# A change to a kernel

A Trainium2 kernel in raw Bass. Each change is traced through the code before it is run; then its result is given, and at the end why.

## The inputs

From the reference program:

~~~python
kernel_name = 'mk_xattn_ffn_d1_seqx_r4_10a197'
~~~

The reference program's inputs, by name, type and shape:

~~~text
x: float32 [16, 112, 256]
ctx_1024: float32 [16, 375, 256]
L0_xattn_w_sim: float32 [768]
L0_xattn_b_sim: float32 [1]
L0_xattn_W_qv: float32 [1024, 256]
L0_xattn_b_qv: float32 [256]
L0_ffn_ln1_w: float32 [4, 256]
L0_ffn_ln2_w: float32 [4, 256]
L0_ffn_wq: float32 [4, 256, 1024]
L0_ffn_wk: float32 [4, 256, 256]
L0_ffn_wv: float32 [4, 256, 256]
L0_ffn_wo: float32 [4, 1024, 256]
L0_ffn_wr: float32 [4, 256, 8]
L0_ffn_wg: float32 [4, 8, 256, 512]
L0_ffn_wu: float32 [4, 8, 256, 512]
L0_ffn_wd: float32 [4, 8, 512, 256]
~~~

## The kernel

This version passes the check below. Parts that the changes do not touch are left out, as marked.

~~~python
from contextlib import ExitStack
import concourse.bass as bass
from concourse import mybir
ALU = mybir.AluOpType
ACT = mybir.ActivationFunctionType
AX_X = mybir.AxisListType.X
F32 = mybir.dt.float32
BF16 = mybir.dt.bfloat16
U32 = mybir.dt.uint32
I32 = mybir.dt.int32
B, S, D = 16, 112, 256
CTX = 375
CR = 125
CB = CTX // CR
L, NH, NKV, HD = 4, 16, 4, 64
FF, E, TOPK = 512, 8, 2
# ... lines 17 to 20 left out
NP = B // PB
TN = PB * S
LEAD = 5
# ... lines 24 to 26 left out
PARTS = ((0, 9), (9, 12), (12, 16))
NPART = len(PARTS)
PN = max(z - a for a, z in PARTS)
WHOLE = -(-(PARTS[0][1] * S * TOPK - E * (SLOT - 1)) // SLOT)
NT = B * S * TOPK // SLOT + E - 1
TILES = ((NT + 1) // 2, NT // 2)
FIRST = PARTS[0][1] * S * TOPK // SLOT + E
FIRST2 = PARTS[1][1] * S * TOPK // SLOT + E
IN_TURN = 8
NK = NT - E
MA = PARTS[0][1] * S // SLOT
MORE = [-(-(z - PARTS[0][1]) * S // SLOT) for a, z in PARTS]
HROWS = NT * SLOT
assert NT % 2 == 1 and WHOLE % 2 == 0
DX = D + 4
EPS = 1e-05
# ... lines 43 to 48 stand in the diff
KP = KB * PAD
BLOCKS = [(i, j) for i in range(QB) for j in range(i + 1)]
C_ID, C_H = 0, 128
C_COS = C_H + PN
C_HEAD = C_COS
C_SIN = C_COS + S
C_LOW = C_SIN + S
C_ONE = C_LOW + S
C_E = C_ONE + 128
C_M = C_E + E
C_T = C_M + MA
C_ROWS = C_T + NK
C_CAUSAL = C_ROWS + 2 * S
C_G = C_CAUSAL + 2 * S
C_TRI = C_G + E
C_END = C_TRI + E * E
# ... lines 65 to 95 left out
        self.engine, self.sem, self.base, self.n = engine, sem, base, 0
# ... lines 97 to 100 left out
def xattn_ffn(nc, x, ctx_1024, w_sim, b_sim, W_qv, b_qv, ln1_w, ln2_w, wq, wk, wv, wo, wr, wg, wu, wd, const, out):
    with ExitStack() as stack:
# ... lines 103 to 157 left out
        prob = parena[:, :].rearrange("q (n k) -> q n k", n=NH)
# ... lines 159 to 213 left out
        rsum = sb("rsum", [S, 2, NH])
        rrec = sb("rrec", [S, NH])
# ... lines 216 to 221 left out
        ps = stack.enter_context(nc.psum_tensor("ps", [128, 8, 512], F32))
# ... lines 223 to 243 left out
        p_v, p_qk, p_sc, p_ot, p_wo, p_t2, p_lg, p_t1, p_rt = (sem(n) for n in (
            "p_v", "p_qk", "p_sc", "p_ot", "p_wo", "p_t2", "p_lg", "p_t1", "p_rt"))
        a_v, a_exp, a_ot, a_sq1, a_xn1, a_t1, a_sq2, a_t2, a_rt = (sem(n) for n in (
            "a_v", "a_exp", "a_ot", "a_sq1", "a_xn1", "a_t1", "a_sq2", "a_t2", "a_rt"))
        d_rope, d_max, d_sum, d_turn, d_wo, d_lg, d_x, d_yr, d_oh, d_rt, d_pos, d_te, d_out, d_gate = (sem(n) for n in (
            "d_rope", "d_max", "d_sum", "d_turn", "d_wo", "d_lg", "d_x", "d_yr", "d_oh", "d_rt", "d_pos", "d_te", "d_out", "d_gate"))
        m_tx, m_g, m_u, m_th, m_dn, moe_done = (sem(n) for n in ("m_tx", "m_g", "m_u", "m_th", "m_dn", "moe_done"))
# ... lines 251 to 262 left out
        def bc(ap, axis, shape):
            return ap.unsqueeze(axis).to_broadcast(shape)
# ... lines 265 to 280 left out
        def _(sp):
# ... lines 282 to 326 left out
            def regroup(l, b):
                sp.wait_ge(d_turn, l * 32 + 2 * b + 2)
                sp.wait_ge(p_ot, l * 32 + 2 * b)
# ... lines 330 to 439 left out
        def _(pool):
# ... lines 441 to 455 left out
            def row_factors(b, out):
                pool.wait_ge(var_ready[out], b + 1)
                eps(norm_factors(rstd[out][:, b:b + 1], moments[out][:, b, 1:2], GB))
                pool.tensor_scalar(shift[out][:, b:b + 1], moments[out][:, b, 0:1], rstd[out][:, b:b + 1], -1.0,
                                   ALU.mult, ALU.mult).then_inc(factors_ready[out], 1)
            def product(b):
# ... lines 462 to 464 left out
                pool.tensor_tensor(ehT[:, b % 4, :, :], encT[:, b % 8, :, :], hqT[:, b % 4, :, :], ALU.mult).then_inc(eh_ready, 1)
# ... lines 466 to 469 left out
            def arrange_weights(n, a0=0, a1=4 * KD):
# ... lines 471 to 473 left out
                for piece in range(a0, a1):
# ... lines 475 to 481 left out
                    last = pool.tensor_scalar(dst, src, -SCALE, None, ALU.mult)
# ... lines 483 to 508 left out
            def rows_in(l, b):
                pool.wait_ge(gathered[b % 2], (l - 1) * (16 * TOPK * B // 2) + (b // 2 + 1) * 16 * TOPK)
                row = x_sb[:, b, 0:D]
                for k in range(TOPK):
                    y = y_in[:, b % 2, k, :]
                    eps(pool.tensor_scalar(y, y, wts[:, b, k:k + 1], None, ALU.mult))
                    ins = pool.tensor_tensor(row, row, y, ALU.add)
                    if k == 0:
                        eps(ins)
                ins.then_inc(d_yr, 1)
                pool.wait_ge(d_yr, l * B + b + 1)
                pool.tensor_scalar(row, row, CLIP, -CLIP, ALU.min, ALU.max).then_inc(d_x, 1)
            def attention(l):
                for b in range(B):
                    g, odd = b // 2, b % 2
                    more = g + 1 < NP
                    if l and b + LEAD + 1 < B:
                        if b + LEAD + 1 == PARTS[0][1]:
                            stored(l, NT)
                        gather(l, b + LEAD + 1)
                    if odd and g + 2 < NP:
                        in_factors(l, g + 2)
                    if odd and more:
# ... lines 532 to 541 stand in the diff
                        scatter_first(l, 0, PARTS[0][1])
            def scatter_row(h, b, k):
                pool.indirect_dma_start(
                    out=sorted_x if h == 0 else sorted_x[0:HROWS - WHOLE * SLOT, :],
                    out_offset=bass.IndirectOffsetOnAxis(ap=pos_x[:, b, k:k + 1], axis=0),
                    in_=x_sb[:, b, :], in_offset=None).then_inc(scattered[min(h, 1)], 16)
            def scatter(h, b):
                for k in range(TOPK):
                    scatter_row(h, b, k)
            def scatter_first(l, a, z):
                if a == 0:
                    pool.wait_ge(d_pos, l * NPART + 1)
                    alone(pool)
                for b in range(a, z):
                    scatter(0, b)
            def move_rows(l):
# ... lines 558 to 628 left out
        def _(pe):
# ... lines 630 to 717 left out
            def scores(l, b, p):
# ... lines 719 to 721 left out
                pe.wait_ge(g_rope, l * 32 + g * 4 + 2 * p + 2)
                def out(j):
                    return ps[0:S, score_bank(b, p) + j, 0:GN].rearrange("q (h k) -> q h k", h=4)
                for part, k0, k1 in ((0, 0, 64), (1, 64, S)):
                    for j in range(2):
                        js = slice(64 * j, 64 * j + 64)
                        pe.matmul(out(j)[:, :, k0:k1], causal_b[js, part, :], bc(rows_b[js, part, k0:k1], 1, [64, 4, k1 - k0]),
                                  start=(part == 0), stop=False)
                for i in range(4):
                    for j in range(2):
                        js = slice(64 * j, 64 * j + 64)
                        last = pe.matmul(out(j)[:, i, :], qT[g % 2][js, 4 * p + i, u * S:u * S + S],
                                         keys[g % 2][js, p, u * S:u * S + S], start=False, stop=(i == 3))
                last.then_inc(p_sc, 1)
            def layer(l, last_layer):
# ... lines 737 to 749 stand in the diff
                                out = ps[64 * j:64 * j + 64, weigh_bank(b, p), 0:GN].rearrange("d (h q) -> d h q", h=4)
                                if q0 == 0:
                                    out = out[:, :, 0:96].rearrange("d h (i q) -> d i h q", i=3)
                                    moved = probT[0:S, 0:3, 4 * unit:4 * unit + 4, :]
                                else:
                                    out, moved = out[:, :, 96:S], probT[0:S, 3, 4 * unit:4 * unit + 4, 0:S - 96]
                                last = pe.matmul(out, v_s[:, b % 4, unit * HD:unit * HD + HD], moved, start=True, stop=True)
                        last.then_inc(p_ot, 1)
                def turn_x(b):
                    bank, c = turned_at(b)
                    pe.wait_ge(d_wo, l * B + b + 1)
                    for k in range(KD):
                        last = pe.transpose(ps[:, bank, c + k * S:c + k * S + S],
                                            x_sb[:, b, 0:D].rearrange("p (m k) -> p k m", k=KD)[:, k], ident[0:S, 0:S])
                    last.then_inc(p_t2, 1)
                def route_logits(b):
                    bank, c = logits_at(b)
                    pe.wait_ge(a_t2, l * B + b + 1)
                    if b:
                        pe.wait_ge(d_lg, l * B + b)
                    for k in range(KD):
# ... lines 771 to 783 stand in the diff
                    N = (PARTS[h][1] - PARTS[h][0]) * TOPK
                    out_w = (N + 1) * E
                    hot = oh_b[h][:, :, :].rearrange("p a e -> p (a e)")
                    pe.matmul(ps[0:S, bank, RANKS:RANKS + out_w], ones_b[:, :], hot[:, 0:out_w], start=True, stop=False)
                    for n in range(2, N + 1):
                        pe.matmul(ps[0:S, bank, RANKS + n * E:RANKS + out_w], ones_b[:, :], hot[:, E:E + out_w - n * E],
                                  start=False, stop=False)
                    pe.matmul(ps[0:S, bank, RANKS:RANKS + out_w], low_b[:, :], hot[:, E:E + out_w], start=False, stop=True).then_inc(p_rt, 1)
                wr_l = wr_s[:, bass.ds(l, 1), :, :].rearrange("p a k e -> p (a k) e")
                def turn_tile(T, u, n, bank=5, at=0):
                    if isinstance(T, int) and WHOLE <= T < WHOLE + 2:
                        pe.wait_ge(ld_late[u], (l + 1) * 16)
                    else:
                        late_one = 0 if isinstance(T, int) and T < WHOLE else 1
                        pe.wait_ge(ld_xe[u], (l * (TILES[u] - 1) - late_one) * 16 + n * 16)
# ... lines 799 to 854 left out
                    if 0 <= m < LOADS:
                        heads_of(n, 0, m, 7)
                def iteration(b):
                    g, odd = b // 2, b % 2
                    more = g + 1 < NP
                    if b:
                        pe.wait_ge(a_exp, l * 32 + (2 if b == 1 else 2 * b - 1))
                        scores(l, b, 0)
                        if b > 1:
                            pe.wait_ge(a_exp, l * 32 + 2 * b)
                        if b == RANK_STEP + 1:
                            pe.wait_ge(d_rt, l * NPART + 1)
                        if b == MID_STEP + 1:
                            pe.wait_ge(d_rt, l * NPART + 2)
                        scores(l, b, 1)
# ... lines 870 to 875 stand in the diff
                        pe.wait_ge(a_v, l * NP + g + 1)
                        heads_of(l, g + 1, 1, 5)
                    if more and odd:
                        pe.wait_ge(d_rope, l * 40 + (g + 1) * LOADS + 2)
                        heads_of(l, g + 1, 3, 5)
                        pe.wait_ge(d_rope, l * 40 + (g + 1) * LOADS + 3)
                        heads_of(l, g + 1, 4, 4)
# ... lines 883 to 889 stand in the diff
                        out_project(b - 2, 1)
                    if more and not odd:
                        pe.wait_ge(d_rope, l * 40 + (g + 1) * LOADS + 1)
                        heads_of(l, g + 1, 2, 4)
                    if more and odd:
                        pe.wait_ge(d_rope, l * 40 + (g + 1) * LOADS + 4)
                        values(l, g + 1, 5)
# ... lines 897 to 904 stand in the diff
                            norm_turn(l, g + 2, k, 4, k * TN)
                    if b == 1:
                        pe.wait_ge(moe_done, l + 1)
                    if b:
                        weigh(b - 1)
                    if b == RANK_STEP or b == MID_STEP:
                        pe.wait_ge(a_exp, l * 32 + 2 * b + 2)
                        count_rows(0 if b == RANK_STEP else 1, 3)
                def tile(T, u, n, early=False, end=False, count=False, routed=False):
                    e = expert_of(T)
                    pe.wait_ge(m_xT, l * NT + T + 1)
                    pe.wait_ge(m_h, l * NT + T - 1)
                    up(T, u, e, wg_s, 2 * u, m_g)
                    if routed:
                        turn_x(B - 1)
# ... lines 920 to 935 left out
                    if early and end:
                        pe.wait_ge(m_h, l * NT + NT - 1)
                        scores(l + 1, 0, 0)
                    if isinstance(T, int) and T <= EARLY:
                        down(T - 1, 1 - u, None, expert_of(T - 1))
                    elif not (isinstance(T, int) and T == EARLY + 1):
                        down(T - 2, u, n - 1 - u - EARLY // 2, expert_of(T - 2))
                def pair(i):
                    tile(i * 2, 0, i + 1)
                    tile(i * 2 + 1, 1, i + 2)
                for b in range(B):
                    iteration(b)
                pe.wait_ge(ld_mw, (l + 1) * 16 * 3 * E)
                pe.wait_ge(d_te, l * 2 + 1)
                e0, e1 = expert_of(0), expert_of(1)
# ... lines 951 to 959 stand in the diff
                weigh(B - 1)
                turn_hidden(0)
                up(1, 1, e1, wu_s, 3, m_u)
                turn_x(B - 2)
                pe.wait_ge(a_ot, l * 32 + 2 * B - 1)
                turn_tile(2, 0, 2)
                route_logits(B - 2)
                for p in range(2):
                    out_project(B - 1, p)
                down(0, 0, None, e0)
                tile(2, 0, 2, routed=True)
                tile(3, 1, 3, count=True)
                for i in range(2, WHOLE // 2):
                    pair(i)
                pe.wait_ge(d_te, l * 2 + 2)
                alone(pe)
                pair(WHOLE // 2)
                with pe.Fori(WHOLE // 2 + 1, AHEAD // 2) as i:
                    pair(i)
                for T in range(AHEAD, NT):
                    tile(T, T % 2, (T + 1) // 2 + 1, early=not last_layer, end=(T == NT - 1))
                turn_hidden(NT - 1)
                down(NT - 2, 1, HID, expert_of(NT - 2))
# ... lines 983 to 1032 left out
        def _(act):
# ... lines 1034 to 1091 left out
                scale = ln1T[:, l, k:k + 1] if isinstance(l, int) else ln1T[:, bass.ds(l, 1), k]
                act.activation(xnT[:, g % 2, k, :], ps[:, bank, at:at + TN], ACT.Copy, scale=scale).then_inc(a_t1, 1)
            def copy_values(l, g, bank):
                act.wait_ge(p_v, l * NP + g + 1)
                c = g % 2 * 2
                act.activation(v_s[:, c:c + 2, :], ps[0:S, bank, :].rearrange("p (u n) -> p u n", u=2), ACT.Copy).then_inc(a_v, 1)
            def exponents(l, b, p, n0=0, n1=8):
                act.wait_ge(d_max, l * 32 + 2 * b + p + 1)
                for n in range(8 * p + n0, 8 * p + n1):
                    bank, h = n // 4 + score_bank(b, p) - 2 * p, n % 4
                    last = act.activation(prob[0:S, n, 0:S], ps[0:S, bank, h * S:h * S + S], ACT.Exp, bias=nmax[:, b % 2, n:n + 1], scale=-1.0, accum_out=rsum[:, b % 2, n:n + 1])
                if n1 == 8:
                    last.then_inc(a_exp, 1)
            def scale_probs(l, b):
                act.wait_ge(d_sum, l * B + b + 1)
                for n in range(8, NH):
# ... lines 1108 to 1115 stand in the diff
                    if b:
                        act.wait_ge(a_sq2, l * B + b)
                    act.activation(xsq[1], x_sb[:, b, 0:D], ACT.Square, scale=1.0 / 16,
                                   accum_out=ms2[:, b:b + 1]).then_inc(a_sq2, 1)
                def copy_out(b):
                    bank, c = turned_at(b)
                    act.wait_ge(p_t2, l * B + b + 1)
                    if b:
                        act.wait_ge(p_lg, l * B + b)
                    for k in range(KD):
                        last = act.activation(x2T[:, k, :], ps[:, bank, c + k * S:c + k * S + S], ACT.Copy,
                                              scale=ln2T[:, bass.ds(l, 1), k])
                    last.then_inc(a_t2, 1)
                def gate_exponents(h):
                    act.wait_ge(d_gate, l * NPART + h + 1)
                    n = PARTS[h][1] - PARTS[h][0]
# ... lines 1132 to 1142 left out
                    if not (isinstance(T, int) and T == 0):
                        act.wait_ge(m_h, l * NT + T)
                    act.activation(th, ps[:, 2 * u, :], ACT.Tanh, scale=er[:, u, 0:1]).then_inc(m_tanh, 1)
                def copy_hidden(T):
                    act.wait_ge(m_th, l * (EARLY + 1) + min(T, EARLY) + 1)
                    if T:
                        act.wait_ge(m_dn, l * NT + (T if T < EARLY else T - 1))
                    act.activation(hidT if T < EARLY else hidT_last, ps[:, 4, :].rearrange("p (c t) -> p c t", c=4),
                                   ACT.Copy).then_inc(m_hT, 1)
                def iteration(b):
                    g, odd = b // 2, b % 2
                    if b > 1:
                        copy_outputs(b - 2, 0)
                        copy_outputs(b - 2, 1)
                    if b + LEAD - 1 < B:
# ... lines 1158 to 1163 stand in the diff
                    if odd and g + 2 < NP:
                        norm_in(l, g + 2)
# ... lines 1166 to 1173 stand in the diff
                    if b == B - 1:
                        act.wait_ge(m_tx, l * NT + 2)
                        copy_tile(0, 0, 5)
                        copy_tile(1, 1, 5, KD * SLOT)
                    if b > 1:
                        square_out(b - 2)
                    if b == RANK_STEP + 1:
                        gate_exponents(0)
                    if b == MID_STEP + 1:
                        gate_exponents(1)
                def early(T, place):
                    n, at = l + 1, T - AHEAD
                    if place == 0:
                        if at == 2:
                            square_in(n, 1)
# ... lines 1189 to 1206 left out
                def tile(T, u, routed=False, ahead=False, end=False):
                    tanh(T, u)
                    if routed:
                        copy_out(B - 1)
                    if isinstance(T, int) and T <= EARLY:
                        copy_hidden(T - 1)
                    if routed:
                        square_out(B - 1)
                    if ahead:
                        early(T, 0)
                    if not end:
                        copy_tile(T + 1, 1 - u)
                    if ahead:
                        early(T, 1)
                for b in range(B):
                    iteration(b)
                copy_outputs(B - 2, 0)
# ... lines 1224 to 1229 stand in the diff
                copy_hidden(0)
                copy_out(B - 2)
                square_out(B - 2)
                copy_tile(2, 0)
                tile(2, 0, routed=True)
                tile(3, 1)
                gate_exponents(2)
                for T in range(4, EARLY + 2):
                    tile(T, T % 2)
                with act.Fori(EARLY // 2 + 1, AHEAD // 2) as i:
                    tile(i * 2, 0)
                    tile(i * 2 + 1, 1)
                for T in range(AHEAD, NT):
                    tile(T, T % 2, ahead=not last_layer, end=(T == NT - 1))
                copy_hidden(NT - 1)
# ... lines 1245 to 1304 left out
        def _(dve):
# ... lines 1306 to 1318 left out
            def row_max(b):
                dve.wait_ge(sim_done, b + 1)
                step(dve.tensor_reduce(row_top[:, b:b + 1], ps[0:S, 3, 0:CTX], AX_X, ALU.max))
                dve.tensor_scalar(row_neg[:, b:b + 1], row_top[:, b:b + 1], -1.0, None, ALU.mult).then_inc(max_ready, 1)
                dve.scalar_tensor_tensor(out=simmax[:, b:b + 1], in0=row_top[:, b:b + 1], scalar=bsim[:, :],
                                         in1=simrow[:, b:b + 1], op0=ALU.add, op1=ALU.add).then_inc(max_ready, 1)
            def scale_batt(m):
                dve.wait_ge(bt_exp, m + 1)
                step(dve.reciprocal(batt_rec[:, m:m + 1], batt_sum[:, m:m + 1]))
                dve.tensor_scalar(batt_row, batt_row, batt_rec[:, m:m + 1], None, ALU.mult).then_inc(bt_row, 1)
            def mix_weights(b):
# ... lines 1330 to 1335 left out
                for k in range(KD):
                    last = dve.scalar_tensor_tensor(out=wmix[:, b % 2, k, :], in0=wqv[:, 6 + k, :], scalar=hcT[:, b, k:k + 1],
                                                    in1=wqv[:, k, :], op0=ALU.mult, op1=ALU.add)
                last.then_inc(wm_ready, 1)
            def reciprocals(b):
                dve.wait_ge(exp_done, b + 1)
                dve.reciprocal(row_rec[:, b:b + 1], row_sum[:, b:b + 1]).then_inc(rec_ready, 1)
            def row_weights(b):
# ... lines 1344 to 1346 left out
                step(dve.scalar_tensor_tensor(out=scratch, in0=enc[:, b, :], scalar=1.0, in1=w1row, op0=ALU.mult, op1=ALU.mult,
                                              accum_out=simrow[:, b:b + 1]))
            def weigh_rows(b):
                dve.wait_ge(encT_ready, b + 1)
                for k in range(KD):
                    last = dve.tensor_scalar(e3T[:, k, :], encT[:, b % 8, k, :], wsT[:, 2, k:k + 1],
                                             wsT[:, 1, k:k + 1], ALU.mult, ALU.add)
                last.then_inc(e3_ready, 1)
            def batt_max(m):
# ... lines 1356 to 1359 left out
                dve.tensor_scalar(batt_neg[:, m:m + 1], batt_top[:, m:m + 1], -1.0, None, ALU.mult).then_inc(bt_top, 1)
# ... lines 1361 to 1366 left out
            def combine(step, l, b):
# ... lines 1368 to 1374 left out
                step(dve.scalar_tensor_tensor(out=row, in0=rows[0], scalar=wts[:, b, 0:1], in1=row, op0=ALU.mult, op1=ALU.add))
                dve.scalar_tensor_tensor(out=row, in0=rows[1], scalar=wts[:, b, 1:2], in1=row,
                                         op0=ALU.mult, op1=ALU.add).then_inc(d_yr, 1)
                dve.wait_ge(d_yr, l * B + b + 1)
            def rows_in(step, l, b):
                combine(step, l, b)
                dve.tensor_scalar(x_sb[:, b, 0:D], x_sb[:, b, 0:D], CLIP, -CLIP, ALU.min, ALU.max).then_inc(d_x, 1)
            def rotate(step, l, g, m, bank, between=None):
                dve.wait_ge(p_qk, l * 40 + g * LOADS + m + 1)
                out_c = k_flat[g % 2] if m == 0 else q_flat[g % 2][:, (m - 1) * GN:m * GN]
                def tokens(t):
                    return t.rearrange("p (b t) -> p b t", b=GB)
                if m == 0 and not (isinstance(l, int) and l == 0 and g == 0):
                    dve.wait_ge(g_rope, l * 32 + g * 4)
                if m == 2:
                    dve.wait_ge(d_rope, l * 40 + g * LOADS + 1)
                if m > 2:
                    dve.wait_ge(g_rope, l * 32 + g * 4 + m - 2)
                alone(dve)
                dve.stream_shuffle(rope[m % 2][:, :], ps[:, bank, 0:GN], [(i + 16) % 32 for i in range(32)]).then_inc(step.sem, 1)
                step.n += 1
                dve.tensor_tensor(tokens(out_c), tokens(ps[:, bank, 0:GN]), bc(cst[:, C_COS:C_COS + S], 1, [128, GB, S]), ALU.mult)
                dve.wait_ge(step.sem, step.base + step.n)
                ins = dve.tensor_tensor(tokens(rope[m % 2][:, :]), tokens(rope[m % 2][:, :]),
                                        bc(cst[:, C_SIN:C_SIN + S], 1, [128, GB, S]), ALU.mult)
                if m == 0:
                    if between and g > 1:
                        ins.then_inc(step.sem, 1)
                        step.n += 1
                        between(2 * g - 3)
                        dve.wait_ge(step.sem, step.base + step.n)
                    else:
                        step(ins)
                    ins = dve.tensor_tensor(out_c, out_c, rope[0][:, :], ALU.add)
                ins.then_inc(d_rope, 1)
            def maxima(step, l, b, p):
                dve.wait_ge(p_sc, l * 32 + 2 * b + p + 1)
                hs = slice(8 * p, 8 * p + 8)
                dve.tensor_reduce(nmax[:, b % 2, hs].rearrange("p (n h) -> p n h", n=2), heads(b, p), AX_X, ALU.min).then_inc(d_max, 1)
            def layer(l, last_layer):
                step = Steps(dve, dv, DVE_LEAD + (DVE_FIRST + (l - 1) * DVE_LAYER if l else 0))
# ... lines 1416 to 1426 stand in the diff
                    if b:
                        dve.wait_ge(ld_pt, (l * B + b - 1 + p) * 16 * len(BLOCKS))
                    elif l:
                        for u in range(2):
                            dve.wait_ge(st_ye[u], l * 16 * TILES[u] + 16)
                    else:
                        for u in range(2):
                            dve.wait_ge(st_ye[u], 16)
                    hs = slice(8 * p, 8 * p + 8)
                    dve.transpose(turned[:, 2 if p else b % 2, :, :, :],
                                  prob[:, hs, :].rearrange("q n (j k) -> q j n k", j=KB)).then_inc(d_turn, 1)
                def add_attention(b):
                    dve.wait_ge(p_wo, l * B + b + 1)
                    bank, c = out_at(b)
                    step(dve.tensor_tensor(x_sb[:, b, 0:D], ps[0:S, bank, c:c + D], x_sb[:, b, 0:D], ALU.add))
                    dve.tensor_scalar(x_sb[:, b, 0:D], x_sb[:, b, 0:D], CLIP, -CLIP, ALU.min, ALU.max).then_inc(d_wo, 1)
# ... lines 1443 to 1457 left out
                def choose(h):
                    b0, b1 = PARTS[h]
                    n, N, hs = b1 - b0, (b1 - b0) * TOPK, slice(b0, b1)
                    hot = hot_all[:, 0:N * E].rearrange("p (a e) -> p a e", e=E)
                    idxf = idxf_all[:, 0:N]
                    step(dve.tensor_copy(idxf.rearrange("p (b k) -> p b k", k=TOPK), idx[:, hs, 0:TOPK]))
                    step(dve.tensor_tensor(hot, bc(idxf, 2, [S, N, E]), bc(cst[0:S, C_E:C_E + E], 1, [S, N, E]), ALU.is_equal))
                    step(dve.tensor_copy(oh_b[h][:, 1:N + 1, :], hot))
                    dve.sem_inc(d_oh, 1)
                def factors(h):
                    b0, b1 = PARTS[h]
                    n, hs = b1 - b0, slice(b0, b1)
                    dve.wait_ge(g_r2, l * NPART + h + 1)
                    dve.tensor_tensor(gate[:, 0, 0:n], top[:, hs, 1], top[:, hs, 0], ALU.subtract)
                    dve.tensor_copy(x_sb[:, hs, D], r2[:, 0:n])
                    step(dve.tensor_scalar(x_sb[:, hs, D + 1], r2[:, 0:n], 0.5, None, ALU.mult))
                    step(dve.tensor_tensor(x_sb[:, hs, D + 2], r2[:, 0:n], x_sb[:, hs, D + 1], ALU.mult))
                    dve.tensor_tensor(gate[:, 0, 0:n], gate[:, 0, 0:n], r2[:, 0:n], ALU.mult).then_inc(d_gate, 1)
                def running(out, values):
                    step(dve.tensor_tensor(tri[:, :, :], bc(values, 1, [S, E, E]),
                                           cst[0:S, C_TRI:C_END].rearrange("p (a e) -> p a e", e=E), ALU.mult))
                    step(dve.tensor_reduce(out, tri[:, :, :], AX_X, ALU.add))
                def spread(row, N):
                    return bc(row, 1, [S, N, E])
                def copy_ranks(h, bank):
                    N = (PARTS[h][1] - PARTS[h][0]) * TOPK
# ... lines 1484 to 1486 left out
                def tiles_of_first():
                    N = PARTS[0][1] * TOPK
                    total = rank_all[:, N * E:(N + 1) * E]
                    step(dve.tensor_tensor(cnt[:, :, :], bc(total, 2, [S, E, MA]), bc(cst[0:S, C_M:C_M + MA], 1, [S, E, MA]), ALU.is_ge))
                    step(dve.tensor_reduce(whole[:, :], cnt[:, :, :], AX_X, ALU.add))
                def starts_of_first():
                    N = PARTS[0][1] * TOPK
                    total = rank_all[:, N * E:(N + 1) * E]
                    running(ends[:, 0, :], whole[:, :])
                    fit = tef[:, 0:WHOLE, 0:E]
                    step(dve.tensor_tensor(fit, bc(ends[0:1, 0, :], 1, [1, WHOLE, E]),
                                           bc(cst[0:1, C_T:C_T + WHOLE], 2, [1, WHOLE, E]), ALU.is_le))
                    step(dve.tensor_reduce(tes[:, 0:WHOLE], fit, AX_X, ALU.add))
                    dve.tensor_copy(tile_e[:, 0:WHOLE], tes[:, 0:WHOLE]).then_inc(d_te, 1)
                    step(dve.tensor_scalar(whole[:, :], whole[:, :], float(SLOT), None, ALU.mult))
                    step(dve.tensor_tensor(over[:, :], total, whole[:, :], ALU.subtract))
                    step(dve.scalar_tensor_tensor(out=first[:, :], in0=ends[:, 0, :], scalar=float(SLOT), in1=whole[:, :],
                                                  op0=ALU.mult, op1=ALU.subtract))
                    step(dve.tensor_tensor(jump[:, :], cst[0:S, C_G:C_G + E], whole[:, :], ALU.subtract))
                    step(dve.tensor_tensor(jump[:, :], jump[:, :], first[:, :], ALU.subtract))
                def place_first(part):
                    N = PARTS[0][1] * TOPK
                    rank = rank_all[:, 0:N * E].rearrange("p (a e) -> p a e", e=E)
                    mask = mask_all[:, 0:N * E].rearrange("p (a e) -> p a e", e=E)
                    far = jump_all[:, 0:N * E].rearrange("p (a e) -> p a e", e=E)
                    if part == 1:
                        step(dve.tensor_tensor(rank, rank, spread(jump[:, :], N), ALU.add))
                        step(dve.tensor_tensor(rank, rank, far, ALU.add))
                        places(0, rank)
                        return
                    step(dve.tensor_tensor(mask, rank, spread(whole[:, :], N), ALU.is_lt))
                    step(dve.tensor_tensor(rank, rank, spread(first[:, :], N), ALU.add))
                    step(dve.tensor_scalar(far, rank, float(WHOLE * SLOT), float(E * SLOT), ALU.is_ge, ALU.mult))
                    step(dve.tensor_tensor(far, far, spread(jump[:, :], N), ALU.subtract))
                    step(dve.tensor_tensor(far, far, mask, ALU.mult))
                def tiles_of_middle():
                    N = (PARTS[1][1] - PARTS[1][0]) * TOPK
# ... lines 1524 to 1526 left out
                    step(dve.tensor_tensor(count, bc(rank[:, N, :], 2, [S, E, MORE[1]]),
                                           bc(cst[0:S, C_M:C_M + MORE[1]], 1, [S, E, MORE[1]]), ALU.is_gt))
# ... lines 1529 to 1532 left out
                    step(dve.scalar_tensor_tensor(out=far_mid[:, :], in0=far_mid[:, :], scalar=float(SLOT), in1=cst[0:S, C_G:C_G + E],
                                                  op0=ALU.mult, op1=ALU.subtract))
                    step(dve.tensor_scalar(far_mid[:, :], far_mid[:, :], float((E - 1) * SLOT), None, ALU.add))
                def place_middle():
                    N = (PARTS[1][1] - PARTS[1][0]) * TOPK
# ... lines 1538 to 1541 left out
                    step(dve.tensor_tensor(far, far, spread(far_mid[:, :], N), ALU.mult))
# ... lines 1543 to 1545 left out
                def open_tiles():
                    step(dve.tensor_scalar(limit[:, :], extra[:, :], float(SLOT), float(SLOT), ALU.mult, ALU.add))
                    step(dve.scalar_tensor_tensor(out=near[:, :], in0=extra[:, :], scalar=0.0, in1=far_mid[:, :],
                                                  op0=ALU.is_gt, op1=ALU.mult))
                    step(dve.tensor_tensor(base[:, :], cst[0:S, C_G:C_G + E], near[:, :], ALU.add))
                def tiles_of_last():
                    N = (PARTS[2][1] - PARTS[2][0]) * TOPK
# ... lines 1553 to 1555 left out
                    step(dve.tensor_tensor(count, bc(rank[:, N, :], 2, [S, E, MORE[2]]),
                                           bc(cst[0:S, C_M:C_M + MORE[2]], 1, [S, E, MORE[2]]), ALU.is_gt))
# ... lines 1558 to 1562 left out
                    step(dve.scalar_tensor_tensor(out=jump[:, :], in0=jump[:, :], scalar=float(SLOT), in1=base[:, :],
                                                  op0=ALU.mult, op1=ALU.subtract))
                    step(dve.scalar_tensor_tensor(out=jump[:, :], in0=jump[:, :], scalar=float(E * SLOT), in1=limit[:, :],
                                                  op0=ALU.add, op1=ALU.subtract))
                def place_last():
                    N = (PARTS[2][1] - PARTS[2][0]) * TOPK
# ... lines 1569 to 1571 left out
                    step(dve.tensor_tensor(far, far, spread(jump[:, :], N), ALU.mult))
# ... lines 1573 to 1575 left out
                def experts_of_later():
                    T = NK - WHOLE
                    step(dve.tensor_tensor(tef[:, :, :], bc(ends[0:1, :, :].rearrange("p a e -> p (a e)"), 1, [1, T, NPART * E]),
                                           bc(cst[0:1, C_T + WHOLE:C_T + NK], 2, [1, T, NPART * E]), ALU.is_le))
                    step(dve.tensor_reduce(tes[:, :], tef[:, :, :], AX_X, ALU.add))
                    for h in range(1, NPART):
                        step(dve.tensor_scalar(tew[:, h - 1, :], tes[:, :], float(h * E), float(E), ALU.is_ge, ALU.mult))
# ... lines 1583 to 1585 left out
                def places(h, rank):
                    b0, b1 = PARTS[h]
                    N = (b1 - b0) * TOPK
                    hot = hot_all[:, 0:N * E].rearrange("p (a e) -> p a e", e=E)
                    y, x = (t[:, b0:b1, :].rearrange("p b k -> p (b k)") for t in (pos, pos_x))
                    step(dve.tensor_tensor(rank, rank, hot, ALU.mult))
                    step(dve.tensor_reduce(posf[:, 0:N], rank, AX_X, ALU.add))
                    step(dve.tensor_copy(y, posf[:, 0:N]))
                    step(dve.tensor_scalar(posn[:, 0:N], y, SLOT - 1, None, ALU.bitwise_and))
                    step(dve.tensor_scalar(posn[:, 0:N], posn[:, 0:N], 2.0, float((NT - 1) * SLOT), ALU.mult, ALU.add))
                    dve.tensor_tensor(x, posn[:, 0:N], y, ALU.subtract).then_inc(d_pos, 1)
                def gates(h):
                    b0, b1 = PARTS[h]
                    n, hs = b1 - b0, slice(b0, b1)
                    dve.wait_ge(a_rt, l * NPART + h + 1)
                    step(dve.tensor_scalar(gate[:, 0, 0:n], gate[:, 1, 0:n], 1.0, None, ALU.add))
                    step(dve.reciprocal(wts[:, hs, 0], gate[:, 0, 0:n]))
                    step(dve.tensor_tensor(wts[:, hs, 1], wts[:, hs, 0], gate[:, 1, 0:n], ALU.mult))
                for b in range(B):
                    g, odd = b // 2, b % 2
                    more = g + 1 < NP
                    if b:
                        maxima(step, l, b, 0)
# ... lines 1609 to 1630 stand in the diff
                        choose(1)
# ... lines 1632 to 1642 stand in the diff
                        place_middle()
                    if l == 0 and b == 0:
                        dve.wait_ge(x_ready, B)
                        dve.sem_inc(d_x, B - LEAD)
                        dve.sem_inc(d_yr, B - LEAD)
                    if b == RANK_STEP:
                        copy_ranks(0, 3)
                        tiles_of_first()
                    if b == RANK_STEP + 1:
                        place_first(0)
                    if b == MID_STEP:
                        copy_ranks(1, 3)
                def hidden(T, u):
                    inner = Steps(dve, dm, l * NT + T)
                    dve.wait_ge(m_tanh, l * NT + T + 1)
                    inner(dve.scalar_tensor_tensor(out=th, in0=th, scalar=1.0, in1=ps[:, 2 * u, :], op0=ALU.add, op1=ALU.mult))
                    dve.wait_ge(m_u, l * NT + T + 1)
                    dve.scalar_tensor_tensor(out=hid, in0=th, scalar=er[:, u, 1:2], in1=ps[:, 2 * u + 1, :],
                                             op0=ALU.mult, op1=ALU.mult).then_inc(m_h, 1)
# ... lines 1662 to 1679 left out
                def early(T):
                    n, at = l + 1, T - AHEAD
                    if 3 <= at < 3 + LOADS:
                        rotate(step, n, 0, at - 3, 7)
                    if at < LEAD:
                        rows_in(step, n, at)
# ... lines 1686 to 1760 left out
            for i in range(-4, B):
# ... lines 1762 to 1787 left out
                if i >= HEAD_STEP:
                    rotate(turns, 0, 0, i - HEAD_STEP, 7)
            mix_weights(B - 3)
            dve.wait_ge(x_ready, LEAD)
            dve.sem_inc(d_x, LEAD)
            dve.sem_inc(d_yr, LEAD)
# ... lines 1794 to 1809 left out
RANK_STEP = PARTS[0][1] + 2
# ... lines 1811 to 1835 left out
~~~

## The check

Each version is built for the chip and then run in the instruction-level simulator with its race detector on. The run must end, and the outputs must be finite and agree with the reference within bounds. A version can fail by a data race, a semaphore race, a deadlock, NaN or inf, wrong values, a read of memory that it has not written, or a refusal by the build. The simulator fills memory that was never written with NaN and refuses most reads of bytes that still belong to an earlier tile.

## Change 1, to the kernel above

~~~diff
--- before.py
+++ after.py
@@ -43,6 +43,7 @@
 CLIP = 100.0
 FAR = 1.0e9
 SCALE = float(HD) ** -0.5
+HALVES = (1, 0)
 KB = 4
 QB = 4
 PAD = 32
@@ -532,10 +533,11 @@
                         add_rotated(l, g + 1, 3)
                     if more:
                         add_rotated(l, g + 1, 4 if odd else 1)
-                    if l and b + LEAD < B:
-                        rows_in(l, b + LEAD)
                     if more and not odd:
                         add_rotated(l, g + 1, 2)
+                    if l and b + LEAD < B:
+                        pool.wait_ge(d_turn, l * 32 + 2 * b + 1)
+                        rows_in(l, b + LEAD)
                     if b == PARTS[0][1] + 1:
                         out_factors(l, 0)
                     if b == RANK_STEP + 2:
@@ -737,13 +739,13 @@
                 def weigh(b):
                     pe.wait_ge(ld_pt, (l * B + b + 1) * 16 * len(BLOCKS))
                     pe.wait_ge(a_v, l * NP + b // 2 + 1)
-                    if 0 < b < B - 1:
-                        pe.wait_ge(d_wo, l * B + b)
                     if b == B - 1:
                         pe.wait_ge(m_xT, l * NT + 2)
-                    for p in range(2):
-                        if p and b:
-                            pe.wait_ge(a_t2, l * B + min(b, B - 2))
+                    for p in HALVES:
+                        if p and b > 1:
+                            pe.wait_ge(a_t2, l * B + b - 1)
+                        if not p and 0 < b < B - 1:
+                            pe.wait_ge(d_wo, l * B + b)
                         for q0 in (0, 96):
                             for j in range(2):
                                 unit = 2 * p + j
@@ -771,13 +773,14 @@
                         last = pe.matmul(ps[0:S, bank, c:c + E], x2T[:, k, :], wr_l[:, k, :],
                                          start=(k == 0), stop=(k == KD - 1))
                     last.then_inc(p_lg, 1)
-                def out_project(b, p):
-                    pe.wait_ge(a_ot, l * 32 + 2 * b + p + 1)
+                def out_project(b, n):
+                    p = HALVES[n]
+                    pe.wait_ge(a_ot, l * 32 + 2 * b + 2)
                     bank, c = out_at(b)
                     for i in range(4):
                         last = pe.matmul(ps[0:S, bank, c:c + D], oT[:, p, i * S:i * S + S], wo_s[:, 4 * p + i, :],
-                                         start=(p == 0 and i == 0), stop=(p == 1 and i == 3))
-                    if p:
+                                         start=(n == 0 and i == 0), stop=(n == 1 and i == 3))
+                    if n:
                         last.then_inc(p_wo, 1)
                 def count_rows(h, bank):
                     pe.wait_ge(d_oh, l * NPART + h + 1)
@@ -870,6 +873,9 @@
                     else:
                         pe.wait_ge(ld_wv, (l + 1) * 16)
                         values(l, 0, 7)
+                    if b > 2:
+                        pe.wait_ge(a_ot, l * 32 + 2 * b - 2)
+                        turn_x(b - 3)
                     if more and not odd:
                         pe.wait_ge(a_t1, l * B + 2 * (g + 1) + 2)
                         heads_of(l, g + 1, 0, 4)
@@ -883,7 +889,6 @@
                     if b == 2:
                         pe.wait_ge(ld_wo, (l + 1) * 16 * 4)
                     if b > 2:
-                        pe.wait_ge(a_ot, l * 32 + 2 * b - 3)
                         route_logits(b - 3)
                     if b > 1:
                         out_project(b - 2, 0)
@@ -897,8 +902,6 @@
                     if b == B - 1:
                         for T in range(2):
                             turn_tile(T, T, 1, 5, T * KD * SLOT)
-                    if b > 1:
-                        turn_x(b - 2)
                     if odd and g + 2 < NP:
                         pe.wait_ge(d_rope, l * 40 + (g + 1) * LOADS + 5)
                         for k in range(KD):
@@ -951,9 +954,10 @@
                 pe.wait_ge(m_xT, l * NT + 2)
                 up(0, 0, e0, wg_s, 0, m_g)
                 up(0, 0, e0, wu_s, 1, m_u)
+                pe.wait_ge(a_ot, l * 32 + 2 * B - 2)
+                turn_x(B - 3)
                 pe.wait_ge(d_rt, l * NPART + 2)
                 up(1, 1, e1, wg_s, 2, m_g)
-                pe.wait_ge(a_ot, l * 32 + 2 * B - 3)
                 route_logits(B - 3)
                 for p in range(2):
                     out_project(B - 2, p)
@@ -1108,8 +1112,9 @@
                     last = act.activation(prob[0:S, n, 0:S], prob[0:S, n, 0:S], ACT.Copy, scale=rrec[:, n:n + 1])
                 last.then_inc(a_norm, 1)
             def layer(l, last_layer):
-                def copy_outputs(b, p):
-                    act.wait_ge(p_ot, l * 32 + 2 * b + p + 1)
+                def copy_outputs(b, n):
+                    p = HALVES[n]
+                    act.wait_ge(p_ot, l * 32 + 2 * b + n + 1)
                     act.activation(oT[:, p, :], ps[:, weigh_bank(b, p), 0:GN], ACT.Copy).then_inc(a_ot, 1)
                 def square_out(b):
                     act.wait_ge(d_wo, l * B + b + 1)
@@ -1158,6 +1163,8 @@
                         square_in(l, b + LEAD - 1)
                     if b:
                         exponents(l, b, 0)
+                        if b > 2:
+                            copy_out(b - 3)
                         exponents(l, b, 1)
                     else:
                         copy_values(l, 0, 7)
@@ -1166,8 +1173,6 @@
                     if odd and g + 1 < NP:
                         copy_values(l, g + 1, 5)
                     scale_probs(l, b)
-                    if b > 1:
-                        copy_out(b - 2)
                     if odd and g + 2 < NP:
                         for k in range(KD):
                             copy_in(l, g + 2, k, 4, k * TN)
@@ -1224,6 +1229,7 @@
                 copy_outputs(B - 2, 1)
                 act.wait_ge(d_turn, l * 32 + 32)
                 tanh(0, 0)
+                copy_out(B - 3)
                 tanh(1, 1)
                 copy_outputs(B - 1, 0)
                 copy_outputs(B - 1, 1)
@@ -1416,11 +1422,13 @@
                 def sums(b, p):
                     dve.wait_ge(a_exp, l * 32 + 2 * b + p + 1)
                     hs = slice(8 * p, 8 * p + 8)
+                    ins = dve.reciprocal(rrec[:, hs], rsum[:, b % 2, hs])
                     if p:
-                        dve.reciprocal(rrec[:, hs], rsum[:, b % 2, hs]).then_inc(d_sum, 1)
+                        ins.then_inc(d_sum, 1)
                     else:
-                        step(dve.reciprocal(rrec[:, hs], rsum[:, b % 2, hs]))
-                        step(dve.tensor_tensor(prob[0:S, hs, 0:S], prob[0:S, hs, 0:S], bc(rrec[:, hs], 2, [S, 8, S]), ALU.mult))
+                        step(ins)
+                def scale_first(b):
+                    step(dve.tensor_tensor(prob[0:S, 0:8, 0:S], prob[0:S, 0:8, 0:S], bc(rrec[:, 0:8], 2, [S, 8, S]), ALU.mult))
                 def turn_probs(b, p):
                     if p:
                         dve.wait_ge(a_norm, l * B + b + 1)
@@ -1609,22 +1617,22 @@
                         if b == MID_STEP:
                             gates(0)
                         maxima(step, l, b, 1)
-                    if b == RANK_STEP + 2:
-                        place_first(1)
                     if b == MID_STEP + 1:
                         tiles_of_middle()
                     if more:
                         rotate(step, l, g + 1, 3 if odd else 0, 5 if odd else 4)
+                        rotate(step, l, g + 1, 4 if odd else 1, 4 if odd else 5)
                     sums(b, 0)
-                    if more:
-                        rotate(step, l, g + 1, 4 if odd else 1, 4 if odd else 5)
                     sums(b, 1)
+                    scale_first(b)
                     if b > 2:
                         take_logits(b - 3)
                     if b > 1:
                         add_attention(b - 2)
                     if b > 2:
                         top_two(b - 3)
+                    if b == RANK_STEP + 2:
+                        place_first(1)
                     if b == RANK_STEP:
                         choose(0)
                     if b == MID_STEP:
@@ -1632,11 +1640,11 @@
                     turn_probs(b, 0)
                     if b == RANK_STEP:
                         factors(0)
-                    if b == RANK_STEP + 1:
-                        starts_of_first()
                     if more and not odd:
                         rotate(step, l, g + 1, 2, 4)
                     turn_probs(b, 1)
+                    if b == RANK_STEP + 1:
+                        starts_of_first()
                     if b == MID_STEP + 1:
                         factors(1)
                         copy_factors(0, 0)
~~~

### Trace

1. The diff, hunk by hunk.
- `HALVES = (1, 0)` is added.
- Pool: `rows_in(l, b + LEAD)` moves behind `add_rotated(.., 2)` and gains a wait on `d_turn`.
- PE `weigh`: half 1 is issued first. `a_t2` at b-1 guards half 1, and `d_wo` guards half 0.
- PE `out_project`: n-th half `p = HALVES[n]`, start/stop by n, wait `a_ot` 2b+2.
- PE iteration: `turn_x(b - 3)` comes early with a wait on `a_ot` 2b-2. The wait 2b-3 and `turn_x(b - 2)` are removed.
- PE tail: `turn_x(B - 3)` is added with wait 2B-2; wait 2B-3 is removed.
- ACT `copy_outputs(b, n)` copies half `HALVES[n]`. `copy_out(b - 3)` sits between the two `exponents`, and `copy_out(B - 3)` follows `tanh(0, 0)`.
- DVE: `sums` loses the multiply, now `scale_first`. The second `rotate`, `place_first(1)` and `starts_of_first` move.

2. Pool wait. Does `d_turn >= l*32+2b+1` close a cycle? It is met by `turn_probs(b, 0)`. On even b the Pool first runs `add_rotated(.., 2)`, whose rotation the DVE issues after `turn_probs(b, 0)`. The DVE work before that turn does not visibly need `rows_in(b + LEAD)`. Each trip needs only the `d_x` counts of earlier trips. No cycle appears.

3. `turn_x(b - 3)` at b=3. PE waits for `a_ot` 4, which is `copy_outputs(1, 1)` at the head of ACT iteration 3, fed by `weigh(1)` in PE iteration 2. `turn_x(0)` needs `d_wo` 1, from `add_attention(0)` in DVE iteration 2, fed by `out_project(0)` in PE iteration 2. ACT `copy_out(0)` then waits `p_t2` 1 and skips `p_lg`. PE reaches `turn_x(0)` after `scores(3, 1)`, which needs only `a_exp` 6 from iteration 2. `route_logits(0)` waits `a_t2` 1, met before `exponents(3, 1)`. No deadlock here. At b=15, `turn_x(12)` needs `d_wo` 13 from DVE iteration 14, which also holds.

4. DVE order. The second `rotate` now precedes `sums(b, 0)`. Heads 4 wait for `d_rope` counts of earlier rotations, and nothing on the PE path to heads 4 or 1 needs this trip's `d_sum`. The new early `copy_out(b - 3)` needs `turn_x(b - 3)` and, for b > 3, `route_logits(b - 4)` of the trip before. `scale_first` reads `rrec[:, 0:8]` after `step(ins)`, and its own step precedes `turn_probs(b, 0)`. `rrec` reuse: `sums(b+1, 0)` waits `a_exp` 2b+3, and ACT issues that after `scale_probs(b)`; in-order ScalarE execution covers the reads. These close.

5. Accumulation order. `out_project(b, 0)` uses half 1 with `start` at n=0, i=0, and `stop` lands at n=1, i=3. Operands `oT[:, p]` and `wo_s[:, 4p+i]` match by p. `a_ot` 2b+2 covers both copies. Values stay the same apart from summation order.

6. `weigh` in the loop. The bank helpers are left out, so banks must come from the passing waits. The old `route_logits(b-3)` waited for `a_ot` 2b-3, exactly the old half 0 copy of b-2. So logits fit half 0's bank, together with the output guarded by `d_wo`, and turned rows fit half 1's bank, guarded by `a_t2`. New middle trip b=8: `weigh(7)` half 1 waits `a_t2` 6, i.e. `copy_out(5)`, the turned block of `turn_x(5)` in that iteration. Half 0 waits `d_wo` 7, `add_attention(6)`, which follows `take_logits(5)` on DVE. Both are covered under this layout. `route_logits(b-3)` stands behind the new 2b-2 wait.

7. Tail before `weigh(15)`. PE waits `a_ot` 30 (`copy_outputs(14, 1)`), then `turn_x(13)` needs `d_wo` 14. ACT runs `tanh(0, 0)`, then `copy_out(13)`, giving `a_t2` 14. `route_logits(13)` and half 1 of `weigh(15)` (15-1=14) both ask for 14. The tail progresses.

8. Tail after `weigh(15)`. The code reads:
`turn_x(B - 2)`
`pe.wait_ge(a_ot, l * 32 + 2 * B - 1)`
`turn_tile(2, 0, 2)`
`route_logits(B - 2)`
The threshold is 31 at l=0, and the diff leaves it alone. Formerly increment 31 was the copy of half 0; `copy_outputs(15, 0)` now has `p = HALVES[0] = 1`, so 31 means half 1 copied. Half 0 is copied at increment 32.

9. What does count 31 protect? `turn_tile` defaults to `bank=5, at=0`. `weigh(B - 1)` waits `m_xT` at l*NT+2, the completion of ACT's `copy_tile(0, 0, 5)` and `copy_tile(1, 1, 5, ..)`, so one half of `weigh(15)` lies in bank 5. Half 1 is the one guarded by `a_t2`, the turned-row bank. Half 0 skips `d_wo` at b=15 although `out_project(14)` has just filled the output bank, so half 0 is not there. Half 0 in bank 5 fits both. Had half 1 been in bank 5, the old wait at 31 would not have protected it.

10. Could 31 serve only `route_logits(14)`? That call has its own `a_t2` 15 wait. ACT issues `copy_out(14)` after both copies and `copy_hidden(0)`, so logits are covered without it. The wait's useful target is therefore `turn_tile(2)`.

11. Does another wait order the new pair? ACT runs `copy_outputs(15, 0)` (half 1), increments to 31, then starts `copy_outputs(15, 1)`, reading `ps[:, weigh_bank(15, 0), 0:448]`. PE passes at 31, and `turn_tile(2, 0, 2)` printed waits concern only `ld_xe`, whose tile 2 load does not depend on this copy. `turn_x(14)` waits `d_wo` 15, from `out_project(14)`, older than `weigh(15)`. `m_xT` was already at 2. The next PE wait that implies increment 32 is `route_logits(14)`, after the transposes. Lines 799 onward of `turn_tile` are left out; the separate wait at 31 indicates that they did not cover this bank.

12. Effect. TensorE transposes into bank 5 are unordered with ScalarE's read of half 0 there. The Trainium skill's PSUM page says that TensorE write and ScalarE read in one bank and quadrant at once raise a collision, and the copied attention values could also be overwritten. The later `out_project(15)` waits for 32, too late to order the tile write.

13. Ranking. No deadlock or build refusal was found: the new operands are the same views with halves swapped. The fault is the stale threshold 31 in the first layer's tail, missing on every schedule as an ordering edge, so the race detector should report it before wrong outputs are compared. The bank of half 0 at b=15 is inferred, leaving some doubt. The forecast is a data race on PSUM bank 5.

Verdict before the run: it fails with a data race (chance of passing: 10 in 100).

### Result

The version failed with a data race.

~~~text
PsumBankConflict: PSUM bank conflict (core 0): Activation READ(ps) and the earlier PE WRITE(ps) both use PSUM bank 5, partitions 0-31, and nothing orders them: the earlier instruction is PE instruction #1406 and engine Activation is only synchronized with PE instructions through #1396.
Prior Instruction I-6095 :  PE Matmult out=[dt.float32@ps_set+2688:[[4096, 128], [1, 128]]] in=[dt.float32@cst_set:[[1163, 128], [1, 128]], dt.float32@xe0_set+1:[[260, 128], [2, 128]]] start_tensor_calc=True stop_tensor_calc=True is_transpose=True tile_size=(128, 128) tile_position=(0, 0)  update:S[m_tx]++1
Current Instruction I-18263 : ACT Activation wait:S[p_ot]>=32 out=[dt.float32@oT_set:[[896, 128], [1, 448]]] in=[dt.float32@ps_set+2560:[[4096, 128], [1, 448]], 0, 1, 0] func=ActivationFunctionType.Copy  update:S[a_ot]++1
~~~

## Trying a fix

Steps 8 and 11 found it. The transpose reading `xe0`, at offset 2688 in bank 5, fits `turn_tile(2, 0, 2)`. The Activation waiting `p_ot` 32 reads offset 2560, the half-0 copy. The stale `a_ot` wait at 2 * B - 1 must become 2 * B.

~~~diff
--- before.py
+++ after.py
@@ -966,5 +966,5 @@
                 up(1, 1, e1, wu_s, 3, m_u)
                 turn_x(B - 2)
-                pe.wait_ge(a_ot, l * 32 + 2 * B - 1)
+                pe.wait_ge(a_ot, l * 32 + 2 * B)
                 turn_tile(2, 0, 2)
                 route_logits(B - 2)
~~~

Increment 32 is the completion of the half-0 copy, so the tile transpose comes after it. Both copies need only `weigh(B - 1)`, issued earlier, and `tanh(1, 1)`, whose gate matmul is also earlier, so no cycle arises. Every layer runs the same line. The other printed `a_ot` waits already cover both halves. The remaining risk is a second race, in the moved transposes or in left-out lines, that this one hid. Chance of passing: 85 in 100.

The patched version passed the check.

The run confirms that waiting for 32 orders the tile 2 transposes after the half 0 copy, a cure that gives up only their unsafe overlap; the patched version was not run on a chip. "Both copies need only `weigh(B - 1)`" and `tanh(1, 1)` is too narrow: ACT's queue also holds the `d_turn` 32 wait and `copy_out(B - 3)` before them. Increment 31 needed these already.

## Why change 1 failed

Before the change, increment 31 at l=0 stood for the half 0 copy, and that protected bank 5. The rule is in the message, and the Trainium skill's PSUM page agrees: a TensorE write together with a ScalarE read in one bank and quadrant collides. A chip is exposed too (not run): if PE runs ahead, the read collides or takes tile data in place of attention output.

The trace in hindsight. Steps 8 and 9 decided it, and both hold: the untouched threshold 31 changed meaning when the halves were swapped, and half 0 of `weigh(15)` lies in bank 5.

The bank in step 9 was inferred, since `weigh_bank` is left out; the message settles it, as 5*512 is the start of the copy's read. Step 11 rested on the omitted rest of `turn_tile`; the message, with ACT synchronized only through #1396 against #1406, and the pass of the patched version settle that no hidden wait ordered it. The layout of logits and turned rows in step 6 rests on inference too; no conflict there was reported in the patched version. In step 3, "needs only `a_exp` 6" is too narrow: `scores(3, 1)` also waits for `g_rope` 8 at l=0, which has no part in this fault.

To carry over. When a change swaps the order in which pieces of work increment a shared counter, recheck every wait on that counter, the untouched ones too: ask which piece each threshold now stands for and which buffer or PSUM bank the accesses behind the wait touch.
